# A change to a kernel

A Trainium2 kernel in Tile for eight cores. Each change is traced through the code before it is run; then its result is given, and at the end why.

## The inputs

From the reference program:

~~~python
kernel_name = 'mk_xattn_ffn_d1_seqx_r4_b41011'
~~~

The reference program's inputs, by name, type and shape, before any split over the cores:

~~~text
x: bfloat16 [16, 100, 1024]
ctx_4096: bfloat16 [16, 361, 1024]
L0_xattn_Wq: bfloat16 [1024, 4096]
L0_xattn_Wk: bfloat16 [1024, 512]
L0_xattn_Wv: bfloat16 [1024, 512]
L0_xattn_Wo: bfloat16 [4096, 1024]
L0_ffn_c1_w: bfloat16 [16, 1024]
L0_ffn_c2_w: bfloat16 [3584, 16]
L0_ffn_w1: bfloat16 [3584, 1024]
L0_ffn_w2t: bfloat16 [3584, 1024]
~~~

## The kernel

This version passes the check below.

~~~python
import numpy as np
import concourse.bass as bass
import concourse.tile as tile
from concourse import mybir
from concourse.libnrt import PhysicalAddress, get_dma_mask_from_physical, logical_to_physical_core_id
from concourse.masks import make_identity
BF = mybir.dt.bfloat16
F32 = mybir.dt.float32
AF = mybir.ActivationFunctionType
OP = mybir.AluOpType
AX = mybir.AxisListType
GROUPS = [list(range(8))]
D = 1024
MT = 8
T = 100
B = 2
C = 361
KV = 461
NKT = 28
INTER = 3584
TAIL = 36
KROWS = [(0, 128), (128, 128), (256, 105), (361, 100)]
def input_shard_spec():
    all8 = ("core_a", "core_b", "hbm")
    return {
        "x": (all8, None, None),
        "ctx_4096": (all8, None, None),
        "L0_ffn_w1": (all8, None),
    }
def kernel(tc, ins, outs):
    nc = tc.nc
    x, ctx = ins["x"], ins["ctx_4096"]
    Wq, Wk, Wv, Wo = (ins["L0_xattn_" + n] for n in ("Wq", "Wk", "Wv", "Wo"))
    c1, c2, w1, w2 = (ins["L0_ffn_" + n] for n in ("c1_w", "c2_w", "w1", "w2t"))
    out = outs[0]
    nc.scalar.preload_act_table_set("natural_log_exp_and_others")
    with (
        tc.tile_pool(name="const", bufs=1) as cp,
        tc.tile_pool(name="persist", bufs=1) as pp,
        tc.tile_pool(name="wts", bufs=3) as wp,
        tc.tile_pool(name="psA", bufs=2, space=bass.MemoryType.PSUM) as psA,
        tc.tile_pool(name="psB", bufs=4, space=bass.MemoryType.PSUM) as psB,
    ):
        def bank(dt=F32):
            return psB.tile([128, 512 if dt == F32 else 1024], dt, name="bank", tag="b")
        ones = cp.tile([128, 128], BF, name="ones")
        nc.vector.memset(ones[:], 1.0)
        ident = cp.tile([128, 128], BF, name="ident")
        make_identity(nc, ident[:])
        mones = cp.tile([128, 128], BF, name="mones")
        nc.vector.memset(mones[:], 1.0 / 1024.0)
        lmin = pp.tile([1, 16], F32, name="lmin")
        smax = pp.tile([128, 1], F32, name="smax")
        good = pp.tile([128, 24], BF, name="good")
        ngood = pp.tile([1, 1], mybir.dt.int32, name="ngood")
        w1T = pp.tile([128, 8, MT, 448], BF, name="w1T")
        w1o = pp.tile([128, 4, MT, 128], BF, name="w1o", tag="w1o")
        xTc = pp.tile([128, MT, B * T], F32, name="xTc")
        mxr = pp.tile([128, B * T], F32, name="mxr")
        OT = pp.tile([128, 32, B * T], BF, name="OT")
        c1T = pp.tile([128, MT, 80], BF, name="c1T")
        c2T = pp.tile([80, INTER], BF, name="c2T")
        ap_ = tc.tile_pool(name="attn", bufs=1)
        attn = ap_.__enter__()
        H = attn.tile([128, MT, B, KV], BF, name="H")
        KT = attn.tile([128, B, 4, KV], BF, name="KT")
        V = attn.tile([128, B, 4, 512], BF, name="V")
        c2x = attn.tile([128, 4, 128], BF, name="c2x")
        with tc.tile_pool(name="stage", bufs=1) as sp:
            stg = wp.tile([128, 8192], BF, name="stg", tag="w")
            cx = stg[:, :6144].rearrange("p (b t d) -> p b t d", b=B, t=3)
            xs = stg[:T, 6144:].rearrange("p (b d) -> p b d", b=B)
            def load_ctx(b):
                for t in range(3):
                    r0, n = KROWS[t]
                    nc.sync.dma_start(cx[:n, b, t], ctx[b, r0 : r0 + n])
            wkv = wp.tile([128, 8192], BF, name="wkv", tag="w")
            wk = wkv[:, :4096].rearrange("p (m n) -> p m n", m=MT)
            wv = wkv[:, 4096:].rearrange("p (m n) -> p m n", m=MT)
            wks = Wk[:, :].rearrange("(m p) n -> p m n", p=128)
            for c in range(4):
                if c == 2:
                    nc.sync.dma_start(xs[:, 0], x[0])
                cs = slice(c * 256, (c + 1) * 256)
                nc.sync.dma_start(cx[:, 0, 0:2, cs], ctx[0, 0:256, cs].rearrange("(t p) d -> p t d", p=128))
                nc.sync.dma_start(cx[:105, 0, 2, cs], ctx[0, 256:361, cs])
                nc.sync.dma_start(wk[:, 2 * c : 2 * c + 2], wks[:, 2 * c : 2 * c + 2])
            nc.sync.dma_start(xs[:, 1], x[1])
            load_ctx(1)
            nc.sync.dma_start(wv, Wv[:, :].rearrange("(m p) n -> p m n", p=128))
            c1s = sp.tile([16, D], BF, name="c1s")
            nc.sync.dma_start(c1s[:], c1[:, :])
            w1s = sp.tile([112, 4, D], BF, name="w1s")
            nc.sync.dma_start(w1s[:], w1[:, :].rearrange("(j p) m -> p j m", p=112))
            c2s = sp.tile([128, 32, 16], BF, name="c2s")
            nc.vector.memset(c2s[:, NKT:], 0.0)
            with nc.allow_non_contiguous_dma(reason="small"):
                nc.sync.dma_start(c2s[:, :NKT], c2[:, :].rearrange("(t p) r -> p t r", p=128))
            xh = sp.tile([T, B, D], BF, name="xh")
            xT = sp.tile([128, MT, B, T], BF, name="xT")
            mxb = sp.tile([T, B, 2, 128], BF, name="mxb")
            lns = {}
            def ln1_stats(b):
                st = sp.tile([T, 2, nc.vector.BN_STATS_DIM], F32, name=f"st{b}")
                for i in range(2):
                    nc.vector.bn_stats(st[:, i], xs[:, b, i * 512 : (i + 1) * 512])
                mv = sp.tile([T, nc.vector.BN_AGGR_DIM], F32, name=f"mv{b}")
                nc.vector.bn_aggr(mv[:], st[:])
                nc.vector.tensor_copy(mxb[:, b, 0], mv[:, 0:1].to_broadcast([T, 128]))
                nc.vector.tensor_scalar(mxb[:, b, 1], mxb[:, b, 0], mv[:, 0:1], -1.0, OP.subtract, OP.mult)
                rs = sp.tile([T, 1], F32, name=f"rs{b}")
                nc.vector.tensor_scalar_add(rs[:], mv[:, 1:2], 1e-5)
                lns[b] = mv, rs
            def ln1(b):
                mv, rs = lns[b]
                nc.scalar.activation(rs[:], rs[:], AF.Ln)
                nc.scalar.activation(rs[:], rs[:], AF.Exp, scale=-0.5)
                nc.vector.tensor_scalar(xh[:, b], xs[:, b], mv[:, 0:1], rs[:], OP.subtract, OP.mult)
            def trb():
                return psA.tile([128, 2, 1024], BF, name="tr", tag="a")[:, 0]
            def tr8(src, n, dst, eng):
                pv = trb().rearrange("p (m n) -> p m n", m=MT)[:, :, :n]
                for m in range(MT):
                    nc.tensor.transpose(pv[:, m], src[:, m * 128 : (m + 1) * 128], ident[:n, :n])
                if eng == 0:
                    nc.vector.tensor_copy(dst, pv)
                else:
                    nc.scalar.copy(dst, pv)
            def turn_ctx(b, t, eng):
                r0, n = KROWS[t]
                tr8(cx[:n, b, t], n, H[:, :, b, r0 : r0 + n], eng)
            def make_k(b, h):
                ps = bank()
                for m in range(MT):
                    nc.tensor.matmul(ps[:, :KV], wk[:, m, h * 128 : (h + 1) * 128], H[:, m, b], start=m == 0, stop=m == MT - 1)
                nc.scalar.copy(KT[:, b, h], ps[:, :KV])
            def make_v(b, t):
                r0, n = KROWS[t]
                w = 512 if b == 0 else 384
                ps = bank()
                for m in range(MT):
                    nc.tensor.matmul(ps[:n, :w], H[:, m, b, r0 : r0 + n], wv[:, m, :w], start=m == 0, stop=m == MT - 1)
                nc.vector.tensor_copy(V[:n, b, t, :w], ps[:n, :w])
            rowm = sp.tile([112, 6], F32, name="rowm")
            c1h = sp.tile([16, 2, D], BF, name="c1h")
            def w1_centre(j):
                nc.scalar.activation(w1s[:, j], w1s[:, j], AF.Copy, accum_out=rowm[:, j : j + 1])
                nc.vector.tensor_scalar_mul(rowm[:, j : j + 1], rowm[:, j : j + 1], 1.0 / D)
                nc.vector.tensor_scalar(w1s[:, j], w1s[:, j], rowm[:, j : j + 1], None, OP.subtract)
            with tc.manual_schedule(engines={mybir.EngineType.PE, mybir.EngineType.Activation, mybir.EngineType.DVE}):
                kb = [bank() for _ in range(4)]
                def spin(n):
                    for _ in range(n):
                        nc.tensor.matmul(kb[3][:, :128], ones[:], ones[:], start=True, stop=True)
                def turn_chunk(c):
                    pv = trb().rearrange("p (m n) -> p m n", m=2)
                    for i in range(2):
                        m = c * 2 + i
                        for t in range(3):
                            r0, n = KROWS[t]
                            nc.tensor.transpose(pv[:, i, r0 : r0 + n], cx[:n, 0, t, m * 128 : (m + 1) * 128], ident[:n, :n])
                    if c >= 2:
                        nc.scalar.copy(H[:, 2 * c : 2 * c + 2, 0, :C], pv[:, :, :C])
                    else:
                        nc.scalar.copy(H[:, 2 * c, 0, :C], pv[:, 0, :C])
                        nc.vector.tensor_copy(H[:, 2 * c + 1, 0, :C], pv[:, 1, :C])
                def k_chunk(c, hs):
                    for h in hs:
                        for m in (2 * c, 2 * c + 1):
                            nc.tensor.matmul(
                                kb[h][:, :C], wk[:, m, h * 128 : (h + 1) * 128], H[:, m, 0, :C],
                                start=m == 0, stop=False, skip_group_check=True,
                            )
                spin(21)
                turn_chunk(0)
                spin(6)
                k_chunk(0, (0,))
                turn_chunk(1)
                ln1_stats(0)
                k_chunk(0, (1, 2, 3))
                k_chunk(1, (0,))
                turn_chunk(2)
                ln1(0)
                k_chunk(1, (1, 2, 3))
                k_chunk(2, (0,))
                turn_chunk(3)
                tr8(xs[:, 0], T, xT[:, :, 0], 1)
                ln1_stats(1)
                k_chunk(2, (1, 2, 3))
                k_chunk(3, (0, 1))
                tr8(xh[:, 0], T, H[:, :, 0, C:KV], 0)
                k_chunk(3, (2, 3))
                ln1(1)
                turn_ctx(1, 0, 1)
                for h in range(4):
                    for m in range(MT):
                        nc.tensor.matmul(
                            kb[h][:, C:KV], wk[:, m, h * 128 : (h + 1) * 128], H[:, m, 0, C:KV],
                            start=False, stop=m == MT - 1, skip_group_check=True,
                        )
                    (nc.vector.tensor_copy if h % 2 else nc.scalar.copy)(KT[:, 0, h], kb[h][:, :KV])
                tr8(xs[:, 1], T, xT[:, :, 1], 0)
                make_v(0, 0)
                turn_ctx(1, 1, 1)
                make_v(0, 1)
                turn_ctx(1, 2, 1)
                make_v(0, 2)
                tr8(xh[:, 1], T, H[:, :, 1, C:KV], 1)
                make_v(0, 3)
                pmx = bank()
                for b in range(B):
                    for i in range(2):
                        nc.tensor.matmul(pmx[:, b * T : (b + 1) * T], mxb[:, b, i], ident[:T, :T], start=i == 0, stop=i == 1)
                nc.vector.tensor_copy(mxr[:], pmx[:, : B * T])
                for m in range(MT):
                    nc.gpsimd.tensor_tensor(xTc[:, m], xT[:, m].rearrange("p b t -> p (b t)"), mxr[:], OP.subtract)
                for h in range(3):
                    make_k(1, h)
                    w1_centre(h)
                nc.scalar.activation(c1s[:], c1s[:], AF.Copy, accum_out=rowm[:16, 4:5])
                nc.vector.tensor_scalar_mul(rowm[:16, 5:6], rowm[:16, 4:5], 1.0 / D)
                nc.vector.tensor_scalar(c1h[:, 0], c1s[:], rowm[:16, 5:6], None, OP.subtract)
                nc.vector.scalar_tensor_tensor(c1h[:, 1], c1s[:], rowm[:16, 5:6], c1h[:, 0], OP.subtract, OP.subtract)
                w1m = pp.tile([128, MT, 448], BF, name="w1m", tag="w1m")
                for t in range(4):
                    make_v(1, t)
                    if t == 0:
                        w1_centre(3)
                    tr8(w1s[:, t], 112, w1m[:, :, t * 112 : (t + 1) * 112], 1)
                nc.gpsimd.memset(good[:], 0.0)
                nc.gpsimd.memset(c1T[:], 0.0)
                ps = bank(BF)
                for j in range(4):
                    nc.tensor.transpose(ps[:, j * 128 : (j + 1) * 128], c2s[:, j * 8 : (j + 1) * 8].rearrange("p t r -> p (t r)"), ident[:])
                nc.vector.tensor_copy(c2x[:], ps[:, :512].rearrange("p (j e) -> p j e", j=4))
                ps = bank(BF)
                for i in range(2):
                    for m in range(MT):
                        o = (i * MT + m) * 16
                        nc.tensor.transpose(ps[:, o : o + 16], c1h[:, i, m * 128 : (m + 1) * 128], ident[:16, :16])
                pv = ps[:, :256].rearrange("p (i m r) -> p i m r", i=2, m=MT)
                nc.vector.tensor_copy(c1T[:, :, 0:16], pv[:, 0])
                nc.vector.tensor_copy(c1T[:, :, 32:48], pv[:, 0])
                nc.vector.tensor_copy(c1T[:, :, 64:80], pv[:, 1])
        gat = w1T[:].rearrange("p r m k -> p r (m k)")
        with tc.collective(replica_groups=GROUPS, shared_outs=[w1T[:]], sems=1) as cc:
            inc = cc.remote_dma_broadcast_einops(
                gat, w1m[:].rearrange("p m k -> p (m k)"), remote_sem=cc.sems[0], repeat="R p f -> S p R f"
            )
            cc.wait_inc(cc.sems[0], inc, acquire=[w1T[:]])
        def rx(m):
            return H[:, m, :, C:KV]
        with tc.tile_pool(name="aw", bufs=2) as aw:
            stot = aw.tile([128, 800], BF, name="stot", bufs=1)
            wqs, QTs, Ps, S1s = {}, {}, {}, {}
            def load_wq(g):
                wqs[g] = wp.tile([128, MT, 1024], BF, name="wq", tag="w")
                src = Wq[:, g * 1024 : (g + 1) * 1024].rearrange("(m p) n -> p m n", p=128)
                nc.sync.dma_start(wqs[g][:, 0:4], src[:, 0:4])
                nc.sync.dma_start(wqs[g][:, 4:8], src[:, 4:8])
            def q_piece(g, hp):
                if hp == 0:
                    QTs[g] = aw.tile([128, B, 8, T], BF, name="QT")
                ps = bank()
                pq = ps[:, :400].rearrange("p (h b t) -> p h b t", h=2, b=B)
                for hh in range(2):
                    h = hp * 2 + hh
                    if (g, h) == (0, 7):
                        pq = bank()[:, :400].rearrange("p (h b t) -> p h b t", h=2, b=B)
                    for m in range(MT):
                        nc.tensor.matmul(pq[:, hh], wqs[g][:, m, h * 128 : (h + 1) * 128], rx(m), start=m == 0, stop=m == MT - 1)
                    if (g, hp) == (0, 3):
                        (nc.scalar.copy if hh else nc.vector.tensor_copy)(QTs[g][:, :, h], pq[:, hh])
                if (g, hp) != (0, 3):
                    nc.vector.tensor_copy(QTs[g][:, :, hp * 2 : hp * 2 + 2].rearrange("p b h t -> p h b t"), pq)
            def s_start(u, t):
                if t == 0:
                    Ps[u] = aw.tile([128, 4, 800], BF, name="P")
                    S1s[u] = aw.tile([128, 800], BF, name="S1")
                return psA.tile([128, 2, 512], F32, name="ss", tag="a")
            def s_half(u, t, ss, hf):
                g, b = divmod(u, 2)
                r0, n = KROWS[t]
                nc.tensor.matmul(ss[:n, hf, :400], KT[:, b, g, r0 : r0 + n], QTs[g][:, b, hf * 4 : hf * 4 + 4], start=True, stop=True)
            def s_exp(u, t, ss):
                P, S1, n = Ps[u], S1s[u], KROWS[t][1]
                nc.scalar.activation(
                    P[:n, t].rearrange("p (f k) -> p f k", f=2), ss[:n, :, :400], AF.Exp, scale=float(128 ** -0.5)
                )
                if t == 1:
                    nc.vector.tensor_tensor(S1[:], P[:, 0], P[:, 1], OP.add)
                elif t:
                    nc.vector.tensor_tensor(S1[:n], S1[:n], P[:n, t], OP.add)
            def s_tile(u, t):
                ss = s_start(u, t)
                for hf in range(2):
                    s_half(u, t, ss, hf)
                s_exp(u, t, ss)
            Rs = {}
            def l_half(u, hf):
                pl = bank()
                nc.tensor.matmul(pl[:, :400], ones[:], S1s[u][:, hf * 400 : hf * 400 + 400], start=True, stop=True)
                nc.vector.tensor_reduce(lmin[:, 2 * u + hf : 2 * u + hf + 1], pl[0:1, :400], AX.X, OP.min)
                if hf == 0 and u == 0:
                    nc.gpsimd.tensor_copy(stot[:], S1s[u][:])
                elif hf == 0:
                    nc.gpsimd.tensor_tensor(stot[:], stot[:], S1s[u][:], OP.add)
                R = aw.tile([128, 400], F32, name="R")
                nc.scalar.activation(R[:], pl[:, :400], AF.Ln)
                nc.scalar.activation(R[:], R[:], AF.Exp, scale=-1.0)
                Rs[u, hf] = R
            def av_half(u, hf):
                g, b = divmod(u, 2)
                sl = slice(hf * 400, hf * 400 + 400)
                po = bank()
                for t in range(4):
                    r0, n = KROWS[t]
                    nc.tensor.matmul(po[:, :400], V[:n, b, t, g * 128 : (g + 1) * 128], Ps[u][:n, t, sl], start=t == 0, stop=t == 3)
                h0 = g * 8 + hf * 4
                nc.vector.tensor_tensor(
                    OT[:, h0 : h0 + 4, b * T : (b + 1) * T],
                    po[:, :400].rearrange("p (h t) -> p h t", h=4),
                    Rs.pop((u, hf))[:].rearrange("p (h t) -> p h t", h=4),
                    OP.mult,
                )
            load_wq(0)
            load_wq(1)
            def late_k():
                ps = bank()
                for m in range(MT):
                    nc.tensor.matmul(ps[:, :KV], wkv3[:, 0, m], H[:, m, 1], start=m == 0, stop=m == MT - 1)
                nc.vector.tensor_copy(KT[:, 1, 3], ps[:, :KV])
            def late_v(ts):
                ps = bank()
                for t in ts:
                    r0, n = KROWS[t]
                    o = (t % 2) * 128
                    for m in range(MT):
                        nc.tensor.matmul(ps[:n, o : o + 128], H[:, m, 1, r0 : r0 + n], wkv3[:, 1, m], start=m == 0, stop=m == MT - 1)
                for t in ts:
                    n = KROWS[t][1]
                    o = (t % 2) * 128
                    nc.vector.tensor_copy(V[:n, 1, t, 384:], ps[:n, o : o + 128])
            nc.gpsimd.memset(c2T[:], 0.0)
            def spread_c2(i):
                dst = c2T[i * 32 : i * 32 + 16].rearrange("r (t e) -> r t e", e=128)
                for t8 in range(8):
                    n = 4 if t8 < 4 else 3
                    nc.sync.dma_start(dst[:, t8 : t8 + (n - 1) * 8 + 1 : 8], c2x[t8 * 16 : t8 * 16 + 16, :n])
            with tc.manual_schedule(engines={mybir.EngineType.PE}):
                for hp in range(4):
                    q_piece(0, hp)
                for u in range(9):
                    g, b = divmod(u, 2)
                    if b == 0 and g in (1, 2):
                        load_wq(g + 1)
                    if u == 5:
                        wkv3 = pp.tile([128, 2, MT, 128], BF, name="wkv3", tag="w1m")
                        for i, src in enumerate((Wk, Wv)):
                            nc.sync.dma_start(wkv3[:, i], src[:, 384:].rearrange("(m p) n -> p m n", p=128))
                    if u in (4, 5, 6):
                        spread_c2(u - 4)
                    if u == 0:
                        first = [s_start(u, t) for t in range(2)]
                        for hf in range(2):
                            for t in range(2):
                                s_half(u, t, first[t], hf)
                        for t in range(2):
                            s_exp(u, t, first[t])
                    elif u < 8:
                        s_tile(u, 0)
                        s_tile(u, 1)
                    if g < 3:
                        q_piece(g + 1, b * 2)
                    elif u == 6:
                        late_k()
                    elif u == 7:
                        late_v((0, 1))
                    if u < 8:
                        s_tile(u, 2)
                    if u:
                        l_half(u - 1, 0)
                        l_half(u - 1, 1)
                        av_half(u - 1, 0)
                    if u < 8:
                        s_tile(u, 3)
                    if g < 3:
                        q_piece(g + 1, b * 2 + 1)
                    elif u == 7:
                        late_v((2, 3))
                    if u:
                        av_half(u - 1, 1)
            nc.vector.tensor_reduce(smax[:], stot[:], AX.X, OP.max)
        nc.gpsimd.tensor_scalar(good[:, 0:1], smax[:], float(2.0 ** 50), None, OP.is_le)
        nc.gpsimd.tensor_scalar(good[0:1, 1:17], lmin[:], float(2.0 ** -60), None, OP.is_ge)
        for i in range(4):
            nc.gpsimd.tensor_copy(w1o[:, i, :, 0:64], w1T[:, 2 * i, :, 384:448])
            nc.gpsimd.tensor_copy(w1o[:, i, :, 64:128], w1T[:, 2 * i + 1, :, 0:64])
        acc = [psA.tile([128, 2, 512], F32, name="acc", tag="a") for _ in range(2)]
        def av(a, m):
            return a[m // 4][:, (m % 4) // 2, (m % 2) * 200 : (m % 2) * 200 + 200]
        def load_wo(g):
            wo = wp.tile([128, 8, D], BF, name="wo", tag="w")
            src = Wo[g * 1024 : (g + 1) * 1024, :].rearrange("(k p) n -> p k n", p=128)
            nc.sync.dma_start(wo[:, 0:4], src[:, 0:4])
            nc.sync.dma_start(wo[:, 4:8], src[:, 4:8])
            return wo
        for g in range(3):
            wo = load_wo(g)
            for k in range(8):
                for m in range(MT):
                    nc.tensor.matmul(
                        av(acc, m), wo[:, k, m * 128 : (m + 1) * 128], OT[:, g * 8 + k],
                        start=g == 0 and k == 0 and m % 2 == 0, stop=False, skip_group_check=True,
                    )
            if g == 0:
                pg = bank()
                nc.tensor.matmul(pg[0:1, :24], ones[:, 0:1], good[:], start=True, stop=True)
                ng = pp.tile([1, 1], F32, name="ng")
                nc.vector.tensor_reduce(ng[:], pg[0:1, :24], AX.X, OP.add)
                nc.vector.tensor_copy(ngood[:], ng[:])
        wo = load_wo(3)
        count = nc.values_load(ngood[:], min_val=0, max_val=144)
        with tc.If(count < 144, preferred_fallthrough_block=False), tc.tile_pool(name="slow", bufs=2) as sl:
            scale = float(128 ** -0.5)
            for a in acc:
                nc.vector.memset(a[:], 0.0)
            with tc.For_i(0, 4) as g:
                with tc.For_i(0, 8) as hh:
                    wqh = sl.tile([128, MT, 128], BF, name="wqh")
                    nc.sync.dma_start(wqh[:], Wq[:, bass.ds(g * 1024 + hh * 128, 128)].rearrange("(m p) n -> p m n", p=128))
                    pq = bank()
                    for m in range(MT):
                        nc.tensor.matmul(pq[:, :200], wqh[:, m], rx(m), start=m == 0, stop=m == MT - 1)
                    qh = sl.tile([128, B, T], BF, name="qh")
                    nc.vector.tensor_copy(qh[:], pq[:, :200].rearrange("p (b t) -> p b t", b=B))
                    for b in range(B):
                        sc = bank()
                        nc.tensor.matmul(sc[:T, :KV], qh[:, b], KT[:, b, bass.ds(g, 1)].rearrange("p o k -> p (o k)"), start=True, stop=True)
                        nm = sl.tile([T, 1], F32, name="nm")
                        nc.vector.tensor_reduce(nm[:], sc[:T, :KV], AX.X, OP.max)
                        nc.vector.tensor_scalar_mul(nm[:], nm[:], -scale)
                        pe = sl.tile([T, KV], F32, name="pe")
                        nc.scalar.activation(pe[:], sc[:T, :KV], AF.Exp, bias=nm[:], scale=scale)
                        ls = sl.tile([T, 1], F32, name="ls")
                        nc.vector.tensor_reduce(ls[:], pe[:], AX.X, OP.add)
                        nc.vector.reciprocal(ls[:], ls[:])
                        pn = sl.tile([T, KV], BF, name="pn")
                        nc.vector.tensor_scalar_mul(pn[:], pe[:], ls[:])
                        pt = bank(BF)
                        for t in range(4):
                            r0, n = KROWS[t]
                            nc.tensor.transpose(pt[:n, t * 128 : t * 128 + T], pn[:, r0 : r0 + n], ident[:T, :T])
                        PT = sl.tile([128, 4, T], BF, name="PT")
                        for t in range(4):
                            n = KROWS[t][1]
                            nc.vector.tensor_copy(PT[:n, t], pt[:n, t * 128 : t * 128 + T])
                        po = bank()
                        for t in range(4):
                            n = KROWS[t][1]
                            nc.tensor.matmul(po[:, :T], V[:n, b, t, bass.ds(g * 128, 128)], PT[:n, t], start=t == 0, stop=t == 3)
                        nc.vector.tensor_copy(OT[:, bass.ds(g * 8 + hh, 1), b * T : (b + 1) * T].rearrange("p o t -> p (o t)"), po[:, :T])
            with tc.For_i(0, 24) as h:
                woh = sl.tile([128, D], BF, name="woh")
                nc.sync.dma_start(woh[:], Wo[bass.ds(h * 128, 128), :])
                for m in range(MT):
                    nc.tensor.matmul(
                        av(acc, m), woh[:, m * 128 : (m + 1) * 128], OT[:, bass.ds(h, 1)].rearrange("p o t -> p (o t)"),
                        start=False, stop=False, skip_group_check=True,
                    )
        ap_.__exit__(None, None, None)
        with tc.tile_pool(name="ffn", bufs=1) as fp, tc.tile_pool(name="fw", bufs=2) as fw:
            x1 = fp.tile([128, MT, 200], F32, name="x1")
            xhi = fp.tile([128, MT, 200], BF, name="xhi")
            xlo = fp.tile([128, MT, 200], BF, name="xlo")
            land = [
                (pp if q == 0 else fp).tile(
                    [T, 7, 512] if q < 3 else [T, 14, 256], BF, name=f"land{q}", tag="w1m" if q == 0 else f"land{q}"
                )
                for q in range(4)
            ]
            pr = bank()
            def c1_mm(i, m):
                n = 80 if i == 0 else 48
                nc.tensor.matmul(
                    pr[:n, :200], c1T[:, m, :n], (xhi, xlo)[i][:, m], start=i == 0 and m == 0, stop=i == 1 and m == MT - 1, skip_group_check=True
                )
            sums = fp.tile([128, 2, 200], BF, name="sums", tag="sums")
            rst = fp.tile([80, 200], BF, name="rst")
            rstd = fp.tile([128, 200], F32, name="rstd")
            def stats():
                pm = bank()
                nc.tensor.matmul(pm[:, :400], mones[:], sums[:].rearrange("p i t -> p (i t)"), start=True, stop=True)
                msq = fw.tile([128, 200], F32, name="msq", tag="tf")
                nc.scalar.activation(msq[:], pm[:, :200], AF.Square)
                nc.vector.tensor_tensor(rstd[:], pm[:, 200:400], msq[:], OP.subtract)
                nc.vector.tensor_scalar(rstd[:], rstd[:], 0.0, 1e-5, OP.max, OP.add)
                nc.scalar.activation(rstd[:], rstd[:], AF.Ln)
                nc.scalar.activation(rstd[:], rstd[:], AF.Exp, scale=-0.5)
            hT = fp.tile([128, NKT, 200], BF, name="hT")
            sq = hT[:, 20:28]
            def w1l(kt, m):
                i, j = divmod(kt, 7)
                if j < 3:
                    return w1T[:, 2 * i, m, j * 128 : (j + 1) * 128]
                if j == 3:
                    return w1o[:, i, m]
                return w1T[:, 2 * i + 1, m, (j - 4) * 128 + 64 : (j - 3) * 128 + 64]
            def inter_mask(c):
                mk = fw.tile([T, B, 512], BF, name="mk")
                for b in range(B):
                    pi = bank()
                    nc.tensor.matmul(pi[:T], rst[:, b * T : (b + 1) * T], c2T[:, c * 512 : (c + 1) * 512], start=True, stop=True)
                    piv = pi[:T].rearrange("p (g e) -> p g e", g=8)
                    mx = fw.tile([T, 8], F32, name="mx")
                    nc.vector.tensor_reduce(mx[:], piv, AX.X, OP.max)
                    nc.vector.tensor_tensor(
                        mk[:, b].rearrange("p (g e) -> p g e", g=8), piv, mx[:].unsqueeze(2).to_broadcast([T, 8, 64]), OP.is_ge
                    )
                return mk
            def mask_apply(c, mk):
                pt = bank(BF)
                pv = pt[:, :800].rearrange("p (k b t) -> p k b t", k=4, b=B)
                for k in range(4):
                    for b in range(B):
                        nc.tensor.transpose(pv[:, k, b], mk[:, b, k * 128 : (k + 1) * 128], ident[:T, :T])
                hv = hT[:, c * 4 : c * 4 + 4].rearrange("p k t -> p (k t)")
                nc.vector.tensor_tensor(hv, hv, pt[:, :800], OP.mult)
            mks = {}
            def w1_mm(c, ph, k, m):
                nc.tensor.matmul(
                    ph[:, k // 2, (k % 2) * 200 : (k % 2) * 200 + 200], w1l(c * 4 + k, m), xhi[:, m],
                    start=m == 0 and k % 2 == 0, stop=m == MT - 1, skip_group_check=True,
                )
            with tc.manual_schedule(engines={mybir.EngineType.PE}):
                for half in range(2):
                    for m in range(half * 4, half * 4 + 4):
                        for k in range(8):
                            nc.tensor.matmul(
                                av(acc, m), wo[:, k, m * 128 : (m + 1) * 128], OT[:, 24 + k],
                                start=False, stop=k == 7, skip_group_check=True,
                            )
                    for i in range(2):
                        ms = slice(half * 4 + i * 2, half * 4 + i * 2 + 2)
                        nc.vector.tensor_tensor(
                            x1[:, ms], acc[half][:, i, :400].rearrange("p (m t) -> p m t", m=2), xTc[:, ms], OP.add
                        )
                        nc.scalar.copy(xhi[:, ms], x1[:, ms])
                        (nc.vector if half else nc.gpsimd).tensor_tensor(xlo[:, ms], x1[:, ms], xhi[:, ms], OP.subtract)
                nc.scalar.activation(sq, xhi[:], AF.Square)
                for i, src in enumerate((xhi, sq)):
                    fold = fw.tile([128, 2, 200], F32, name="fold", bufs=1)
                    nc.gpsimd.tensor_tensor(fold[:], src[:, 0:2], src[:, 2:4], OP.add)
                    for m in (4, 6):
                        nc.gpsimd.tensor_tensor(fold[:], fold[:], src[:, m : m + 2], OP.add)
                    nc.gpsimd.tensor_tensor(sums[:, i], fold[:, 0], fold[:, 1], OP.add)
                for m in range(MT):
                    nc.gpsimd.tensor_tensor(x1[:, m], x1[:, m], mxr[:], OP.add)
                for c in range(8):
                    if c < 7:
                        ph = psA.tile([128, 2, 512], F32, name="ph", tag="a")
                        if c == 0:
                            for m in range(4):
                                c1_mm(0, m)
                            for k in range(4):
                                for m in range(4):
                                    w1_mm(c, ph, k, m)
                        for k in range(4):
                            for m in range(4 if c == 0 else 0, MT):
                                w1_mm(c, ph, k, m)
                            if c == 0 and k == 1:
                                for m in range(4, MT):
                                    c1_mm(0, m)
                            if c == 0 and k == 2:
                                for m in range(MT):
                                    c1_mm(1, m)
                                nc.vector.tensor_copy(rst[:], pr[:80, :200])
                                nc.vector.tensor_tensor(rst[32:48], pr[32:48, :200], rst[32:48], OP.subtract)
                            for cc_, ck in ((0, (1, 0)), (1, (1, 2))):
                                if (c, k) == ck:
                                    mks[cc_] = inter_mask(cc_)
                            if c >= 2 and k == 0:
                                mks[c] = inter_mask(c)
                        nc.scalar.activation(
                            hT[:, c * 4 : c * 4 + 4].rearrange("p (f k) t -> p f (k t)", f=2), ph[:, :, :400], AF.Relu
                        )
                    if c == 4:
                        stats()
                    if c:
                        mask_apply(c - 1, mks.pop(c - 1))
            land.append(pp.tile([TAIL, 7, 256], BF, name="land4", tag="w1o"))
            pid = nc.sync.partition_id()
            NP = 6
            with tc.collective(replica_groups=GROUPS, shared_outs=[t[:] for t in land], sems=NP) as cc:
                oqs, oTs, accs = [], [], []
                def w2_part(q, w2s, part):
                    seq = [(k, m) for k in range(NKT) for m in range(2)] if q == 0 else [(k, m) for m in range(2) for k in range(NKT)]
                    for k, m in seq[part]:
                        nc.tensor.matmul(
                            accs[q][m], w2s[:, k, m * 128 : (m + 1) * 128], hT[:, k], start=k == 0, stop=k == NKT - 1,
                        )
                def combine(q, m):
                    tf = fw.tile([128, 200], F32, name="tf")
                    nc.vector.tensor_tensor(tf[:], accs[q][m], rstd[:], OP.mult)
                    nc.vector.tensor_tensor(oTs[q][:, m], tf[:], x1[:, q * 2 + m], OP.add)
                def turn(q, m):
                    pt = bank(BF)
                    pv = pt[:T, :256].rearrange("p (b n) -> p b n", b=B)
                    for b in range(B):
                        nc.tensor.transpose(pv[:, b], oTs[q][:, m, b * T : (b + 1) * T], ident[:])
                    nc.scalar.copy(oqs[q][:, :, m * 128 : (m + 1) * 128], pv)
                toks = [(0, T), (T, T - TAIL), (2 * T - TAIL, TAIL)]
                def last_mm(w2s, acc, i, m):
                    r0, n = toks[i]
                    for k in range(NKT):
                        nc.tensor.matmul(
                            acc[:, m], w2s[:, k, m * 128 : (m + 1) * 128], hT[:, k, r0 : r0 + n],
                            start=m == 0 and k == 0, stop=k == NKT - 1, skip_group_check=True,
                        )
                def last_combine(acc, i):
                    r0, n = toks[i]
                    tf = fw.tile([128, 200], F32, name="tf")
                    tv = tf[:, : 2 * n].rearrange("p (m t) -> p m t", m=2)
                    nc.vector.tensor_tensor(tv, acc, rstd[:, r0 : r0 + n].unsqueeze(1).to_broadcast([128, 2, n]), OP.mult)
                    nc.vector.tensor_tensor(oTs[3][:, :, r0 : r0 + n], tv, x1[:, 6:8, r0 : r0 + n], OP.add)
                def last_turn(i, dst):
                    r0, n = toks[i]
                    pt = bank(BF)
                    for m in range(2):
                        nc.tensor.transpose(pt[:n, m * 128 : (m + 1) * 128], oTs[3][:, m, r0 : r0 + n], ident[:])
                    nc.scalar.copy(dst, pt[:n, :256])
                with tc.manual_schedule(engines={mybir.EngineType.PE}):
                    for q in range(4):
                        w2s = wp.tile([128, NKT, 256], BF, name="w2s", tag="w")
                        src = w2[:, q * 256 : (q + 1) * 256].rearrange("(k p) n -> p k n", p=128)
                        nc.sync.dma_start(w2s[:, 0:14], src[:, 0:14])
                        nc.sync.dma_start(w2s[:, 14:28], src[:, 14:28])
                        oTs.append(fw.tile([128, 2, 200], BF, name="oT"))
                        oqs.append(fp.tile([T, B, 256], BF, name=f"oq{q}"))
                        if q < 3:
                            accs.append([psA.tile([128, 2, 512], F32, name="acc2", tag="a")[:, 0, :200], bank()[:, :200]])
                            w2_part(q, w2s, slice(0, 28))
                            if q:
                                turn(q - 1, 0)
                                turn(q - 1, 1)
                            w2_part(q, w2s, slice(28, 56))
                            combine(q, 0)
                            combine(q, 1)
                        else:
                            oq3b = fp.tile([TAIL, 256], BF, name="oq3b", tag="sums")
                            ends = [oqs[3][:, 0], oqs[3][: T - TAIL, 1], oq3b[:]]
                            for i in range(3):
                                n = toks[i][1]
                                acc3 = psA.tile([128, 2, 512], F32, name="acc2", tag="a")[:, 0, : 2 * n].rearrange("p (m t) -> p m t", m=2)
                                last_mm(w2s, acc3, i, 0)
                                if i == 0:
                                    turn(2, 0)
                                    turn(2, 1)
                                else:
                                    last_turn(i - 1, ends[i - 1])
                                last_mm(w2s, acc3, i, 1)
                                last_combine(acc3, i)
                            last_turn(2, ends[2])
                pieces = [(land[q][:], oqs[q][:].rearrange("p b n -> p (b n)")) for q in range(3)]
                pieces += [(land[3][:, 0:7], ends[0]), (land[3][: T - TAIL, 7:14], ends[1]), (land[4][:], ends[2])]
                for arm in tc.SwitchCoreId([mybir.EngineType.Pool], n=128):
                    base = arm.logical - arm.logical % 8
                    phys = [logical_to_physical_core_id(base + r, arm.node_id_4, trn_type="TRN2") for r in range(8)]
                    me = arm.logical % 8
                    masks = [get_dma_mask_from_physical(phys[r], phys[0]) for r in range(1, 8)]
                    if me == 0:
                        cc.wait_entry_barrier(synchronizes=[t[:] for t in land])
                        for i, (dst, _) in enumerate(pieces):
                            cc.wait_inc(cc.sems[i], sum(bin(k).count("1") for k in masks), acquire=[dst])
                    else:
                        pa = PhysicalAddress.from_phys(phys[0], node_id=arm.node_id_4)
                        for i, (dst, src) in enumerate(pieces):
                            cc.remote_dma(
                                dst[:, me - 1], src, remote_sem=cc.sems[i],
                                pid=pa.pnc, routing_id=pa.rid, dma_engine_mask=masks[me - 1],
                            )
            for q in range(3):
                sl = slice(q * 256, (q + 1) * 256)
                with tc.If(pid == 0):
                    nc.sync.dma_start(out[0:2, :, sl].rearrange("b t n -> t b n"), oqs[q][:])
                    nc.sync.dma_start(
                        out[2:16, :, sl].rearrange("(r b) t n -> t (r b) n", b=B),
                        land[q][:].rearrange("p r (b n) -> p (r b) n", b=B),
                    )
            for i, (r0, n) in enumerate(toks):
                b, r = divmod(r0, T)
                with tc.If(pid == 0):
                    nc.sync.dma_start(out[b, r : r + n, 768:], pieces[3 + i][1])
                    nc.sync.dma_start(
                        out[2:16, r : r + n, 768:].rearrange("(r b) t n -> b t r n", b=B)[b], pieces[3 + i][0]
                    )
~~~

## The check

Each version is built for the chip and then run in the instruction-level simulator with its race detector on. The run must end, and the outputs must be finite and agree with the reference within bounds. A version can fail by a data race, a semaphore race, a deadlock, NaN or inf, wrong values, a read of memory that it has not written, or a refusal by the build. The simulator fills memory that was never written with NaN and refuses most reads of bytes that still belong to an earlier tile. Tile gives a tile its slot at its first write; tiles of one tag take their slots in the order in which the code first writes them, while other ready work may be reordered; a deadlock over slots is found when the kernel is built. The race detector takes semaphore waits and drains, with what follows from them, as order. Queue order serves between TensorE's matmuls and transposes, except in the row-tile case below; on another engine it does not order a compute instruction's write after an earlier compute instruction's read, whatever the distance. It also counts as data races, when nothing orders them, two engines on one PSUM bank and 32-partition quadrant, reads included; two matmuls from different row tiles of one tiling mode into one bank and quadrant; and two Pool instructions in which different Q7 cores both read or both write the same 16 partitions, the cores being counted from each operand's start partition. A wait on an engine's compute instruction covers its earlier compute instructions. Most reads of SBUF or PSUM bytes last written under another tensor's name are refused, padding included.

## Change 1, to the kernel above

~~~diff
--- before.py
+++ after.py
@@ -18,7 +18,7 @@
 KV = 461
 NKT = 28
 INTER = 3584
-TAIL = 36
+TAIL = 48
 KROWS = [(0, 128), (128, 128), (256, 105), (361, 100)]
 def input_shard_spec():
     all8 = ("core_a", "core_b", "hbm")
@@ -368,26 +368,27 @@
                         for t in range(2):
                             s_exp(u, t, first[t])
                     elif u < 8:
+                        if u == 7:
+                            late_v((0, 1))
                         s_tile(u, 0)
                         s_tile(u, 1)
                     if g < 3:
                         q_piece(g + 1, b * 2)
                     elif u == 6:
                         late_k()
-                    elif u == 7:
-                        late_v((0, 1))
-                    if u < 8:
+                    if u < 7:
                         s_tile(u, 2)
                     if u:
                         l_half(u - 1, 0)
                         l_half(u - 1, 1)
                         av_half(u - 1, 0)
+                    if u == 7:
+                        s_tile(u, 2)
+                        late_v((2, 3))
                     if u < 8:
                         s_tile(u, 3)
                     if g < 3:
                         q_piece(g + 1, b * 2 + 1)
-                    elif u == 7:
-                        late_v((2, 3))
                     if u:
                         av_half(u - 1, 1)
             nc.vector.tensor_reduce(smax[:], stot[:], AX.X, OP.max)
@@ -586,6 +587,8 @@
                         )
                     if c == 4:
                         stats()
+                        for m in (6, 7):
+                            nc.gpsimd.tensor_tensor(x1[:, m], x1[:, m], rstd[:], OP.divide)
                     if c:
                         mask_apply(c - 1, mks.pop(c - 1))
             land.append(pp.tile([TAIL, 7, 256], BF, name="land4", tag="w1o"))
@@ -610,25 +613,30 @@
                         nc.tensor.transpose(pv[:, b], oTs[q][:, m, b * T : (b + 1) * T], ident[:])
                     nc.scalar.copy(oqs[q][:, :, m * 128 : (m + 1) * 128], pv)
                 toks = [(0, T), (T, T - TAIL), (2 * T - TAIL, TAIL)]
-                def last_mm(w2s, acc, i, m):
+                def last_seed(acc, i):
                     r0, n = toks[i]
-                    for k in range(NKT):
+                    nc.vector.tensor_copy(acc, x1[:, 6:8, r0 : r0 + n])
+                def last_mm(w2s, acc, i, m, ks):
+                    r0, n = toks[i]
+                    for k in ks:
                         nc.tensor.matmul(
                             acc[:, m], w2s[:, k, m * 128 : (m + 1) * 128], hT[:, k, r0 : r0 + n],
-                            start=m == 0 and k == 0, stop=k == NKT - 1, skip_group_check=True,
+                            start=False, stop=k == NKT - 1, skip_group_check=True,
                         )
                 def last_combine(acc, i):
                     r0, n = toks[i]
-                    tf = fw.tile([128, 200], F32, name="tf")
-                    tv = tf[:, : 2 * n].rearrange("p (m t) -> p m t", m=2)
-                    nc.vector.tensor_tensor(tv, acc, rstd[:, r0 : r0 + n].unsqueeze(1).to_broadcast([128, 2, n]), OP.mult)
-                    nc.vector.tensor_tensor(oTs[3][:, :, r0 : r0 + n], tv, x1[:, 6:8, r0 : r0 + n], OP.add)
+                    rs = rstd[:, r0 : r0 + n].unsqueeze(1).to_broadcast([128, 2, n])
+                    nc.vector.tensor_tensor(oTs[3][:, :, r0 : r0 + n], acc, rs, OP.mult)
                 def last_turn(i, dst):
                     r0, n = toks[i]
                     pt = bank(BF)
                     for m in range(2):
                         nc.tensor.transpose(pt[:n, m * 128 : (m + 1) * 128], oTs[3][:, m, r0 : r0 + n], ident[:])
-                    nc.scalar.copy(dst, pt[:n, :256])
+                    if i < 2:
+                        nc.scalar.copy(dst, pt[:n, :256])
+                    else:
+                        nc.scalar.copy(dst[:, :128], pt[:n, :128])
+                        nc.vector.tensor_copy(dst[:, 128:], pt[:n, 128:256])
                 with tc.manual_schedule(engines={mybir.EngineType.PE}):
                     for q in range(4):
                         w2s = wp.tile([128, NKT, 256], BF, name="w2s", tag="w")
@@ -652,13 +660,15 @@
                             for i in range(3):
                                 n = toks[i][1]
                                 acc3 = psA.tile([128, 2, 512], F32, name="acc2", tag="a")[:, 0, : 2 * n].rearrange("p (m t) -> p m t", m=2)
-                                last_mm(w2s, acc3, i, 0)
+                                last_seed(acc3, i)
+                                last_mm(w2s, acc3, i, 0, range(NKT))
                                 if i == 0:
                                     turn(2, 0)
                                     turn(2, 1)
-                                else:
+                                last_mm(w2s, acc3, i, 1, range(0, 14))
+                                if i:
                                     last_turn(i - 1, ends[i - 1])
-                                last_mm(w2s, acc3, i, 1)
+                                last_mm(w2s, acc3, i, 1, range(14, NKT))
                                 last_combine(acc3, i)
                             last_turn(2, ends[2])
                 pieces = [(land[q][:], oqs[q][:].rearrange("p b n -> p (b n)")) for q in range(3)]
~~~

### Trace

1. The diff, in order.
   - `TAIL` 36→48: `toks`, `land4` (tag "w1o"), `oq3b` (tag "sums"), `ends`, `pieces`, output rows.
   - The `u` loop: at u=7 `late_v((0, 1))` goes ahead of `s_tile(7, 0)`, `s_tile(7, 2)` goes behind `av_half(6, 0)`, `late_v((2, 3))` follows it. Tags "a", "b", V, S1, P.
   - After `stats()`: Pool divides `x1[:, 6]` and `x1[:, 7]` by `rstd` in place.
   - `last_seed`: VectorE writes x1 slices into acc3 (psA, tag "a"). `last_mm` takes `ks` and has `start=False`.
   - `last_combine`: one multiply, no x1 add, no "tf" tile.
   - `last_turn(2)`: the copy is split between ScalarE and VectorE.
   - The q=3 loop: a seed first, m=1 split at k=14, `last_turn(i - 1)` between the parts.

2. TAIL. `toks` = (0,100), (100,52), (152,48); the sum is 200 and the ranges join. `divmod(152, 100)` gives b=1, r=52, so rows 52..99; the middle piece gives b=1, rows 0..51. `land[3][: T - TAIL, 7:14]` is 52 rows, and its source `oqs[3][:52, 1]` is 52 rows. `land4` is [48,7,256], 3584 bytes per partition in a tag sized by w1o at 8192. `oq3b` takes 512 bytes in a tag sized by `sums` at 800. Are the semaphore counts hurt? The waits sum mask bits, not rows. Rows of 100, 64 and 36 become 100, 52 and 48, all still multiples of 4, so any engine count that divided the old three divides the new ones if it is 1, 2 or 4; the mask widths are not printed. No fault shows here.

3. The u loop. At u=6: s_tile 0, 1, `late_k`, s_tile 2 through `u < 7`, as before. At u=7: `late_v((0,1))`, s_tile 0, 1, l_half(6,0), l_half(6,1), av_half(6,0), s_tile 2, `late_v((2,3))`, s_tile 3, av_half(6,1). At u=8: no s_tile; l_half(7,·), av_half(7,·). Does anything read late V early? The columns 384: for b=1 belong to g=3, b=1, that is u=7, whose av_half runs at u=8, behind both late_v calls. `wkv3` is loaded at u=5 and already used by `late_k` at u=6.

4. Can the new order lock slots? psB has four: late_v(0,1), l(6,0), l(6,1), po(6,0), then late_v(2,3) takes a fifth and needs late_v(0,1) released by its VectorE copies, which depend only on earlier matmuls. psA: `s_tile(7,2)` needs ss of tile 0 released by `s_exp(7,0)`, which depends on earlier PE work. P and S1 of u=7 take slots of u=5, whose last readers are av_half(5,1) and l_half(5,·) at u=6. R has two slots; R(6,·) replace R(5,·), consumed by av_half(5,·). No instruction waits on a later one in PE order.

5. The divide. x1 gets `mxr` added on Pool before the c loop; `rstd` is finished by the ScalarE Exp in `stats()`. The Pool op reads fp32 SBUF [128,200] twice and writes fp32 SBUF, with no PSUM operand. Tile orders it after the Exp and ahead of the seed's read. All operands start at partition 0, so each Q7 core keeps its own 16 partitions. The Trainium skill does not say whether Pool accepts `divide`, which leaves a small residue. Who else reads x1[:,6:8]? `combine` reads q*2+m for q<3, that is 0..5; `xhi` and `xlo` were made earlier. Algebra: (x1/rstd + acc)·rstd = x1 + acc·rstd, and rstd is positive through the max and the 1e-5. Values hold if the accumulator really adds onto the seed.

6. Does the matmul add onto the seed, or overwrite it? The Trainium skill's PSUM page states that VectorE writes leave the has_written bits alone, and that a matmul without `first_mm` adds where the bit is set and overwrites where clear. So the bits of bank 0, columns 0..2n-1, decide, as earlier matmuls left them. Tag "a" order: ph for c=0..6, acc2 for q=0, 1, 2, then acc3 for i=0, 1, 2, in two slots of two banks each.
   - acc2: `[:, 0, :200]`, `start=k == 0`, M=128. The k=0 matmul clears bank 0 in all four quadrants and sets columns 0..199; the later 27 keep them set.
   - acc3 i=0 needs columns 0..199 (2·100): all set. The limit is met exactly, with none over.
   - i=1 needs 0..103; i=2 needs 0..95, in a slot whose columns stayed set.

7. Suppose the slots do not alternate: could an acc3 take a slot last used by a ph? In ph bank 0, k=0 m=0 clears and sets 0..199, and k=1 without start overwrites and sets 200..399. Columns 0..199 are set there too. A third acc3 over an earlier acc3 changes nothing, since no start occurs. The interfering `start=True` of `acc2[1]` and of the transposes is in psB banks. Hence every product adds to the seed in every placement.

8. Is every byte that the accumulate reads written under acc3's name? `last_seed` writes `acc` as [128,2,n], exactly the 2n columns that both m groups touch. The copy is fp32 to PSUM, a legal 4-byte write. VectorE's seed against PE in that bank: both accesses are on the acc3 tile, so the seed precedes the first matmul and the combine follows the last. Release of the old tile precedes the seed.

9. Seed slots on VectorE: seed(0) needs q1's slot, freed by combine(1,0); seed(1) needs q2's, freed by combine(2,0); seed(2) needs acc3(0)'s, freed by last_combine(0). Each release rests on PE work ahead of the matmuls that wait. `last_turn(0)` sits after half of `last_mm(1, 1)`; it needs last_combine(0), fed by matmuls of i=0. No cycle.

10. The split copy in `last_turn(2)`: does ScalarE on `pt[:48, :128]` meet VectorE on `pt[:48, 128:256]`? One bank, quadrants 0 and 1, two readers: a collision if simultaneous. Both views belong to the one tile `pt`, and Tile serializes any same-bank pair of two engines within a tensor, so the second copy waits. Both halves of `oq3b` are written before the remote DMA and the store read it, and both writers are tracked. Transposes of 128 columns have even runs.

11. Weighing. The riskiest access is the unstarted accumulate onto a VectorE seed; `start=k == 0` on the 200-column acc2 leaves exactly the bits that acc3 needs. The split read is closed by bank tracking. What remains is the legality of the Pool divide and the unseen DMA masks. The forecast is a pass.

Verdict before the run: it passes the check (chance of passing: 80 in 100).

### Result

The version was refused by the build.

~~~text
AssertionError: tensor_tensor on nc.gpsimd: divide with in0 dt.float32, in1 dt.float32 and out dt.float32 has no Pool-engine datapath: with a floating-point out the Pool engine runs only pow, or add, subtract and mult on floating-point inputs (neuron-cc: NCC_IBIR766 "the Pool engine only supports pow/add/subtract/mult for float TensorTensor", or NCC_IXCG966 / NCC_IXCG083 when in0 is a 32- or 64-bit integer); use nc.vector.tensor_tensor
~~~

## Trying a fix

The build names a `tensor_tensor` on `nc.gpsimd` with `divide`, in0, in1 and out all dt.float32. Only one line matches: the new loop after `stats()`, which divides `x1[:, m]` by `rstd[:]` for m 6 and 7; `x1` and `rstd` are both F32 tiles. In a `tensor_tensor` with a floating-point output the Pool engine runs only pow, or add, subtract and mult on floating-point inputs. Step 5 saw this legality as a residue and still forecast a pass. The other `nc.gpsimd.tensor_tensor` calls use add or subtract, so none repeats the slip. A repair must still supply x1/rstd, because `last_combine` multiplies seed and products by `rstd` together. VectorE is the engine the message names, and moving the one operation there keeps the seed and the algebra unchanged.

~~~diff
--- before.py
+++ after.py
@@ -589,5 +589,5 @@
                         stats()
                         for m in (6, 7):
-                            nc.gpsimd.tensor_tensor(x1[:, m], x1[:, m], rstd[:], OP.divide)
+                            nc.vector.tensor_tensor(x1[:, m], x1[:, m], rstd[:], OP.divide)
                     if c:
                         mask_apply(c - 1, mks.pop(c - 1))
~~~

The refused Pool operation is gone, and VectorE gets the same SBUF fp32 operands, all starting at partition 0. Tile makes the divide wait for the Pool add of `mxr` and for the Exp that writes `rstd`; neither depends on later VectorE work, so no cycle arises. No tile or space is added. The build stopped before any run, so the unstarted accumulation onto the seed, the 52 and 48 row sends and the new psB order remain untested; the code supports all three. Chance of passing: 83 in 100.

The patched version stopped with an error in the simulator.

~~~text
concourse.bass_interp.WorkerFailure: Worker process crashed during simulation: 1 (exit code 1), 2 (exit code 1), 3 (exit code 1), 4 (exit code 1), 5 (exit code 1), 6 (exit code 1), 7 (exit code 1), 8 (exit code 1)
Worker 1 raised NotImplementedError: DVE TensorTensor wait:S[Activation_88]>=107 out=[dt.float32@x1_1740_set+1200:[[1600, 128], [1, 200]]] in=[dt.float32@x1_1740_set+1200:[[1600, 128], [1, 200]], dt.float32@rstd_1750_set:[[200, 128], [1, 200]]] op=AluOpType.divide  layer=timed_kernel: divide has no VectorE implementation on trn2 (neuron-cc rejects it); use GpSimd
(The other workers' errors are in this exception's `raised`, and on stderr.)
~~~

### A second try, on top of the first

The first cause was right, but its patch fell short: the build now passes, and the same `divide` fails on the engine that received it. Worker 1's message names a DVE TensorTensor whose output and first input are `x1` at +1200, which is 6 times 200, so m is 6, and whose second input is `rstd`. It says that divide has no VectorE implementation on trn2. It points to GpSimd, yet the build refused that engine for fp32. Hence no engine tried takes this divide, and a repair has to form x1/rstd without it. `nc.vector.reciprocal`, already used on `ls`, gives 1/rstd once, and a Pool `mult`, which the first message lists as supported, scales both x1 slices. A tile of tag "tf" holds the reciprocal, since `rstd` itself is still read by `combine` and `last_combine`.

~~~diff
--- before.py
+++ after.py
@@ -588,6 +588,8 @@
                     if c == 4:
                         stats()
+                        rinv = fw.tile([128, 200], F32, name="rinv", tag="tf")
+                        nc.vector.reciprocal(rinv[:], rstd[:])
                         for m in (6, 7):
-                            nc.vector.tensor_tensor(x1[:, m], x1[:, m], rstd[:], OP.divide)
+                            nc.gpsimd.tensor_tensor(x1[:, m], x1[:, m], rinv[:], OP.mult)
                     if c:
                         mask_apply(c - 1, mks.pop(c - 1))
~~~

No divide remains, and both replacements are forms the messages or the kernel support. `rstd` is positive, so the reciprocal is finite, and its rounding lies far below the bf16 output's. The tag "tf" has two slots of 800 bytes, so no space is added; `rinv` follows `msq` and is released after two Pool multiplies, ahead of the first `combine` that needs its slot. The accumulation onto the seed and the new row split remain unproven, which holds the chance down. Chance of passing: 85 in 100.

The patched version passed the check.

The patched version passed, so a VectorE reciprocal with two Pool multiplies cures the fault for the check; it was not run on a chip. It keeps the whole change: the division becomes two rounded operations, and the extra tile shares the slots of tag "tf". The other hunks passed together, and no run tested one alone. The first try's cause says step 5 "still forecast a pass"; that forecast stands in step 11.

## Why change 1 failed

The first message gives the rule for Pool: with a floating-point output, a tensor_tensor divide has no datapath there. The second run adds a rule that this one hid: VectorE has no divide for a TensorTensor on trn2 either, so that message's advice to use `nc.vector.tensor_tensor` does not help here. The kernel before the change was protected because it has no `OP.divide`: its elementwise quotient by `ls` goes through `nc.vector.reciprocal` and a multiply, and `last_combine` added `x1` after the multiply by `rstd`.

On a chip. The build refuses this version, so no program exists and nothing reaches a chip.

The trace in hindsight. Step 5 met the deciding line and let it go as "a small residue". It checked dtype, memory and partitions but treated the operation itself as probably legal, and step 11 carried it forward only as a remainder. The printed code gave a warning: `OP.divide` appears nowhere else, and every other Pool tensor_tensor is an add or a subtract. The exact list of permitted operations comes from the message.

Step 2 leaves the send's engine counts conditional ("if it is 1, 2 or 4"); the patched version keeps `TAIL = 48`, and it passed. Step 10 rightly lets Tile order the two readers of `pt`; that split copy also stands in the patched version. The seeding argument of steps 6 to 8 is consistent with the pass in the simulator; a run on a chip is not shown.

To carry over. When a change puts an elementwise operation on an engine where the kernel never ran it, check the operation as well as dtype and memory. A floating-point tensor_tensor divide is refused on Pool and has no VectorE implementation on trn2; form it from a reciprocal and a multiply.
